# A change to a kernel

A Trainium2 kernel in raw Bass for eight cores. Each change is traced through the code before it is run; then its result is given, and at the end why.

## The reference

~~~python
import numpy as np
import jax
import jax.numpy as jnp
def _softmax(x, axis=-1):
    return jax.nn.softmax(x, axis=axis)
def _gelu(x):
    return jax.nn.gelu(x, approximate=True)
def _silu(x):
    return jax.nn.silu(x)
def _sigmoid(x):
    return jax.nn.sigmoid(x)
def _layernorm(x, axis=-1, eps=1e-5):
    m = jnp.mean(x, axis=axis, keepdims=True)
    v = jnp.var(x, axis=axis, keepdims=True)
    return (x - m) / jnp.sqrt(v + eps)
def _scatter_add(tgt, idx, src, axis=0):
    return tgt.at[idx].add(src)
def _segment_sum(src, seg, n):
    return jax.ops.segment_sum(src, seg, n)
kernel_name = 'mk_seq_postln_d1_jaxref_1024_2afbf0'
def setup_inputs(seed: int = 0):
    np.random.seed(seed)
    _w = jnp.asarray
    def _L0_attn_setup():
        import jax, jax.numpy as jnp
        import numpy as np
        EPS = 1e-06
        N_HEADS = 16
        def elu_feature_map(x):
            return jax.nn.elu(x) + 1.0
        key = jax.random.key(seed)
        ks = jax.random.split(key, 5)
        B, S, D = (4, 4096, 1024)
        scale = 1.0 / np.sqrt(D)
        x = jax.random.normal(ks[0], (B, S, D), dtype=jnp.float32)
        Wq = jax.random.normal(ks[1], (D, D), dtype=jnp.float32) * scale
        Wk = jax.random.normal(ks[2], (D, D), dtype=jnp.float32) * scale
        Wv = jax.random.normal(ks[3], (D, D), dtype=jnp.float32) * scale
        Wo = jax.random.normal(ks[4], (D, D), dtype=jnp.float32) * scale
        return {'x': x, 'Wq': Wq, 'Wk': Wk, 'Wv': Wv, 'Wo': Wo}
    _L0_attn_in = _L0_attn_setup()
    def _L0_ffn_setup():
        import jax, jax.numpy as jnp
        import numpy as np
        DIM = 1024
        HIDDEN = 3072
        SCALE = 1.0 / 127.0
        def _dequant(w_int, dtype):
            return w_int.astype(dtype) * jnp.asarray(SCALE, dtype)
        key = jax.random.key(seed)
        k_x, k_g, k_u, k_d = jax.random.split(key, 4)
        x = jax.random.normal(k_x, (4, 2048, DIM), dtype=jnp.float32)
        w_gate = jax.random.randint(k_g, (HIDDEN, DIM), -127, 128, dtype=jnp.int32)
        w_up = jax.random.randint(k_u, (HIDDEN, DIM), -127, 128, dtype=jnp.int32)
        w_down = jax.random.randint(k_d, (DIM, HIDDEN), -127, 128, dtype=jnp.int32)
        return {'x': x, 'w_gate': w_gate, 'w_up': w_up, 'w_down': w_down}
    _L0_ffn_in = _L0_ffn_setup()
    _d = {
        "L0_attn_x": _L0_attn_in["x"],
        "L0_attn_Wq": _L0_attn_in["Wq"],
        "L0_attn_Wk": _L0_attn_in["Wk"],
        "L0_attn_Wv": _L0_attn_in["Wv"],
        "L0_attn_Wo": _L0_attn_in["Wo"],
        "L0_ffn_w_gate": _L0_ffn_in["w_gate"],
        "L0_ffn_w_up": _L0_ffn_in["w_up"],
        "L0_ffn_w_down": _L0_ffn_in["w_down"],
    }
    _x0 = _d["L0_attn_x"]
    _d["L0_attn_x"] = jax.random.normal(jax.random.fold_in(jax.random.key(seed), 1), (16, 2048, 1024), dtype=_x0.dtype)
    del _x0
    return _d
def reference(L0_attn_x, L0_attn_Wq, L0_attn_Wk, L0_attn_Wv, L0_attn_Wo, L0_ffn_w_gate, L0_ffn_w_up, L0_ffn_w_down):
    def _L0_attn_ref(x, Wq, Wk, Wv, Wo):
        import jax, jax.numpy as jnp
        import numpy as np
        EPS = 1e-06
        N_HEADS = 16
        def elu_feature_map(x):
            return jax.nn.elu(x) + 1.0
        B, S, D = x.shape
        H = N_HEADS
        hd = D // H
        q = (x @ Wq.T).reshape(B, S, H, hd)
        k = (x @ Wk.T).reshape(B, S, H, hd)
        v = (x @ Wv.T).reshape(B, S, H, hd)
        q = elu_feature_map(q)
        k = elu_feature_map(k)
        KV = jnp.einsum('bshd,bshe->bhde', k, v)
        out = jnp.einsum('bshd,bhde->bshe', q, KV)
        k_sum = k.sum(axis=1)
        z = jnp.einsum('bshd,bhd->bsh', q, k_sum)[..., None]
        out = out / (z + EPS)
        out = out.reshape(B, S, D)
        return out @ Wo.T
    def _L0_ffn_ref(x, w_gate, w_up, w_down):
        import jax, jax.numpy as jnp
        import numpy as np
        DIM = 1024
        HIDDEN = 3072
        SCALE = 1.0 / 127.0
        def _dequant(w_int, dtype):
            return w_int.astype(dtype) * jnp.asarray(SCALE, dtype)
        wg = _dequant(w_gate, x.dtype)
        wu = _dequant(w_up, x.dtype)
        wd = _dequant(w_down, x.dtype)
        gate = jnp.einsum('bsd,hd->bsh', x, wg)
        up = jnp.einsum('bsd,hd->bsh', x, wu)
        h = jax.nn.silu(gate) * up
        return jnp.einsum('bsh,dh->bsd', h, wd)
    x = L0_attn_x
    x = _layernorm(x + _L0_attn_ref(x, L0_attn_Wq, L0_attn_Wk, L0_attn_Wv, L0_attn_Wo), axis=-1)
    x = _layernorm(x + _L0_ffn_ref(x, L0_ffn_w_gate, L0_ffn_w_up, L0_ffn_w_down), axis=-1)
    return x
~~~

## The kernel

This version passes the check below. Parts that the changes do not touch are left out, as marked.

~~~python
import contextlib
import numpy as np
import concourse.bass as bass
import concourse.mybir as mybir
from concourse.bass_utils import run_bass_kernel_spmd
F32 = mybir.dt.float32
BF16 = mybir.dt.bfloat16
I32 = mybir.dt.int32
AF = mybir.ActivationFunctionType
ALU = mybir.AluOpType
AXX = mybir.AxisListType.X
NCORES = 8
SEQ = 2048
NSEQ = 2
D = 1024
KT = 8
H = 16
HD = 64
FF = 3072
NM = 24
NPAIR = NM // 2
TOKENS = NSEQ * SEQ
NTILE = TOKENS // 512
NCH = TOKENS // 128
SCH = SEQ // 128
NPASS = 4
CPP = NCH // NPASS
UNITS = 2 * NPAIR
INV127 = 1.0 / 127.0
EPS_ATTN = 1e-6
EPS_LN = 1e-5
A11, A22, SUM_D, SUM_R, SUM_T, DIF_L, DIF_R = range(7)
class Signals:
# ... lines 34 to 41 left out
    def then_inc(self, inst, name, key, by=1):
        inst.then_inc(self.sem(name), by)
        self.now[name] += by
        self.counts[name, key] = self.now[name]
    def wait_all(self, eng, name):
        self.sem(name)
        if self.now[name]:
            self.wait_ge(eng, name, ("all", self.now[name]))
    def wait_ge(self, eng, name, key):
        value = key[1] if isinstance(key, tuple) and key[0] == "all" else self.counts.get((name, key), 1)
        covered = self.passed.setdefault(id(eng), {})
        if covered.get(name, 0) < value:
# ... lines 54 to 61 stand in the diff
        order += [("K", SCH + i), ("V", SCH + i)]
        if i == 0:
            order.append(("S", 0))
# ... lines 65 to 69 left out
    for i in range(SCH):
        order.append(("Q", SCH + i))
        if i == 0:
            order.append(("S", 1))
        if i in WO_A3:
# ... lines 75 to 87 stand in the diff
STAGE = (("D", 0), ("O", 0), ("O", 1), ("D", 1), ("O", 2), ("D", 2), ("O", 3), ("D", 3),
         ("O", 4), ("D", 4), ("O", 5), ("T", 0), ("D", 5), ("O", 6), ("T", 1), ("O", 7),
# ... lines 90 to 93 left out
def emit(counts):
# ... lines 95 to 97 left out
    xt_hbm = nc.dram_tensor("xt", [NTILE, 128, KT * 512], F32, kind="ExternalInput")
    w_hbm = {n: nc.dram_tensor(n + "_t", [KT, 128, D], F32, kind="ExternalInput")
             for n in ("wk", "wv", "wq", "wo")}
    gu_hbm = nc.dram_tensor("gu", [UNITS, 128, 2048], I32, kind="ExternalInput")
    wd_hbm = nc.dram_tensor("wdi", [NM // 4, 128, 4 * D], I32, kind="ExternalInput")
    out_hbm = nc.dram_tensor("out", [TOKENS, D], F32, kind="ExternalOutput")
    gus_hbm = nc.dram_tensor("gus", [UNITS, 128, 7 * 512], BF16)
    kvwo_hbm = nc.dram_tensor("kvwo", [NSEQ, KT, 128, D], BF16)
    q_hbm = nc.dram_tensor("qs", [NCH, 128, D], BF16)
    with contextlib.ExitStack() as ctx:
        E = ctx.enter_context
        S = Signals(nc, ctx, counts)
        @contextlib.contextmanager
        def overlay():
            with contextlib.ExitStack() as st:
                yield lambda *a: st.enter_context(nc.sbuf_tensor(*a))
        with overlay() as A:
            wk = A("wk", [128, KT, D], BF16)
            wv = A("wv", [128, KT, D], BF16)
            wo = A("wo", [128, KT, D], BF16)
        with overlay() as A:
# ... lines 119 to 138 stand in the diff
            v_tm = A("v_tm", [128, 4, D], BF16)
        ln1T = E(nc.sbuf_tensor("ln1T", [128, KT, 1024], BF16))
        with overlay() as A:
            kvbd0 = A("kvbd0", [128, KT, 128], BF16)
            k_early = A("k_early", [128, 4, D], BF16)
# ... lines 144 to 155 left out
        tmp_u = E(nc.sbuf_tensor("tmp_u", [128, 6, 512], F32))
        tmp_g = E(nc.sbuf_tensor("tmp_g", [128, 6, 512], F32))
# ... lines 158 to 164 stand in the diff
        eps = E(nc.sbuf_tensor("eps", [128, 1], F32))
        stats = E(nc.sbuf_tensor("stats", [128, 8, 8], F32))
        ps0 = E(nc.psum_tensor("ps0", [128, 1024], F32))
# ... lines 168 to 170 left out
        xT = ([xT03[:, t, :, :] for t in range(4)] + [xT45[:, t, :, :] for t in range(2)]
# ... lines 172 to 180 left out
        gu_banks = (bank_a, bank_b, bank_c, bank_e)
        t_of = {"b11": ln1T[:, 0:4, 0:512], "b22": ln1T[:, 4:8, 512:1024],
# ... lines 183 to 189 stand in the diff
            return k_early[:, c - 4, :] if 4 <= c < 8 else k_tm[:, c % 4, :]
        def o_bank(P, k):
            if P == 0:
                return ring_bank("O", k) if ("O", k) in RING_POS else ps0
            return (ps2, ps3)[k % 2]
# ... lines 195 to 201 stand in the diff
            return (ps1, ps0)[k % 2]
        def kvwo_of(P, pair):
# ... lines 204 to 208 left out
        def tensor_program(t):
            def ring_free(kind, key):
                n = RING_POS[kind, key]
# ... lines 212 to 245 stand in the diff
                                      w[:, j, hl * 512:(hl + 1) * 512],
                                      start=(j == 0), stop=(j == KT - 1))
                S.then_inc(mm, done, c)
            def kv_product(c):
# ... lines 250 to 256 stand in the diff
                    mm = t.matmul(ps0[:, p * 128:(p + 1) * 128],
                                  v_tm[:, c % 4, p * 128:(p + 1) * 128],
                                  k_slot(c)[:, p * 128:(p + 1) * 128],
                                  start=(c % SCH == 0 and p % 4 == 0),
                                  stop=(c % SCH == SCH - 1), skip_group_check=True)
                S.then_inc(mm, "kv_prod", c)
            def kv_wo(s, p):
                ring_free("W", (s, p))
                S.wait_ge(t, "kvbd_made", s)
                S.wait_ge(t, "wo_ld", s)
                for hl in range(2):
                    mm = t.matmul(ring_bank("W", (s, p))[:, hl * 512:(hl + 1) * 512],
                                  kvbd[s][:, p, :], wos[s][:, p, hl * 512:(hl + 1) * 512],
                                  start=True, stop=True)
                S.then_inc(mm, "w_prod", (s, p))
            def k_sum(s):
# ... lines 273 to 275 left out
                for hl in range(2):
                    mm = t.matmul(ring_bank("S", s)[:, hl * 512:(hl + 1) * 512], ones[:],
                                  ksum_acc[:, hl * 512:(hl + 1) * 512], start=True, stop=True)
                S.then_inc(mm, "s_prod", s)
            def o_proj(P, k):
# ... lines 281 to 298 left out
                for p in range(KT):
                    w = kvwo_of(P, p)
                    for hl in range(2):
                        mm = t.matmul(bank[:, hl * 512:(hl + 1) * 512],
# ... lines 303 to 306 left out
            def bank_ready(P, pair, m, mat):
# ... lines 308 to 319 left out
                elif P == 0:
                    if m in ("m3", "m2", "m1"):
                        for kind, key in RING[-3:]:
                            S.wait_ge(t, FREED[kind], key)
# ... lines 324 to 334 left out
            def gate_up(P, pair):
                if pair == 0:
                    for k in range(4):
                        S.wait_ge(t, "t_sum", (P, k))
# ... lines 339 to 345 stand in the diff
                            S.wait_ge(t, "c3", (P, pair, mat))
                        elif m == "m4":
# ... lines 348 to 350 left out
                        first = m in ("m3", "m2", "m1", "m6")
                        for j in range(4):
                            mm = t.matmul(gu_banks[b][mat],
# ... lines 354 to 358 left out
                        S.then_inc(mm, m, (P, pair, mat))
            def down(P, k):
# ... lines 361 to 365 left out
                elif k == 1:
                    S.wait_ge(t, "c22", (P, NPAIR - 1, 1))
                else:
                    S.wait_ge(t, "d_sum", (P, k - 2))
                for m in range(NM):
                    if k == 0 and m == 0:
                        S.wait_ge(t, "h11", (P, NPAIR - 2))
                        S.wait_ge(t, "h22", (P, NPAIR - 2))
                        S.wait_ge(t, "h21", (P, NPAIR - 2))
                    if k == 0 and m == NM - 2:
                        S.wait_ge(t, "h11", (P, NPAIR - 1))
                        S.wait_ge(t, "h22", (P, NPAIR - 1))
                        S.wait_ge(t, "h21", (P, NPAIR - 1))
                    if P == 0 and k == 0 and m % 4 == 0:
                        S.wait_ge(t, f"wd_ld{m // 4}", 0)
                    for hl in range(2):
                        mm = t.matmul(bank[:, hl * 512:(hl + 1) * 512],
                                      h[:, m, k * 128:(k + 1) * 128],
# ... lines 384 to 404 stand in the diff
                project("V", SCH + i, wv, "v_proj")
# ... lines 406 to 422 left out
            for P in range(NPASS):
                for pair in range(NPAIR):
                    gate_up(P, pair)
                for what, k in STAGE:
                    if what == "D":
                        down(P, k)
                    elif what == "O" and P + 1 < NPASS:
                        o_proj(P + 1, k)
# ... lines 431 to 447 stand in the diff
            def query_inverse(i):
                zs, zi = zr[:, i % 2, 0, :], zr[:, i % 2, 1, :]
# ... lines 450 to 460 stand in the diff
                    S.wait_ge(v, "v_proj", NCH - 1)
# ... lines 462 to 464 left out
                acc = ps0[:].rearrange("p (c d) -> p c d", c=KT)
# ... lines 466 to 482 stand in the diff
                    S.then_inc(v.tensor_scalar(st[:, 2:3], st[:, 0:1], -1.0 / D, None, ALU.mult),
                               f"{what}_nm", key)
                    S.wait_ge(v, f"{what}_nm", key)
                    S.then_inc(v.tensor_tensor(st[:, 3:4], st[:, 2:3], st[:, 2:3], ALU.mult),
                               f"{what}_msq", key)
                    return
                S.wait_ge(v, f"{what}_msq", key)
                S.wait_ge(v, f"{what}_sq", key)
# ... lines 491 to 572 left out
            def ff_h12(P, pair):
                S.wait_ge(v, "silu12", (P, pair))
                S.wait_ge(v, "c12", (P, pair, 1))
                if pair == 0:
                    if P > 0:
                        S.wait_ge(v, "d_proj", (P - 1, 7))
                    else:
# ... lines 580 to 583 left out
                        S.wait_ge(v, f"qT{(NCH - 2) % 2}", NCH - 2)
                        S.wait_ge(v, f"qT{(NCH - 1) % 2}", NCH - 1)
                        S.wait_ge(v, "z_sum", NCH - 1)
                S.then_inc(v.tensor_tensor(h[:, 2 * pair, 512:1024], bank_a[1], silu[:, 0, :],
                                           ALU.mult), "h12", (P, pair))
            def ff_h21(P, pair):
# ... lines 590 to 597 stand in the diff
                    unit_sums(UNITS_A1[c])
            for i in range(SCH):
                if i > 0:
# ... lines 601 to 607 stand in the diff
                if i in O_A2:
                    o_residual(0, O_A2[i])
# ... lines 610 to 617 stand in the diff
                if k is not None:
# ... lines 619 to 628 left out
            for P in range(NPASS):
                for pair in range(NPAIR):
# ... lines 631 to 637 left out
                    ff_h12(P, pair)
# ... lines 639 to 645 stand in the diff
                    elif what == "O" and P + 1 < NPASS:
# ... lines 647 to 650 left out
        def scalar_program(a):
            def key_exp(c):
                S.wait_ge(a, "k_proj", c)
# ... lines 654 to 661 stand in the diff
                    S.wait_ge(a, "kv_prod", c - 4)
                S.then_inc(a.activation(v_tm[:, c % 4, :], ring_bank("V", c)[:], AF.Copy),
                           "v_copied", c)
            def query_exp(i):
# ... lines 666 to 675 stand in the diff
                    S.wait_ge(a, "zq", SCH - 1)
                S.then_inc(a.activation(ksum[:], ring_bank("S", s)[:], AF.Copy), "ksum_bc", s)
            def kvwo_evict(s, p):
                S.wait_ge(a, "w_prod", (s, p))
                S.then_inc(a.activation(wos[s][:, p, :], ring_bank("W", (s, p))[:], AF.Copy),
                           "w_evicted", (s, p))
            def inv_std(what, key, st):
                S.wait_ge(a, f"{what}_var", key)
                S.wait_ge(a, "eps_set", 0)
                S.then_inc(a.activation(st[:, 5:6], st[:, 4:5], AF.Ln, bias=eps[:]),
                           f"{what}_log", key)
                S.wait_ge(a, f"{what}_log", key)
                S.then_inc(a.activation(st[:, 6:7], st[:, 5:6], AF.Exp, scale=-0.5),
                           f"{what}_rstd", key)
                S.wait_ge(a, f"{what}_rstd", key)
                S.then_inc(a.activation(st[:, 7:8], st[:, 2:3], AF.Copy, scale=st[:, 6:7]),
# ... lines 692 to 706 left out
            def o_norm(P, k):
                st = stats[:, k % 4, :]
                inv_std("o", (P, k), st)
                S.then_inc(a.activation(ln1_of(P, k), x_f[:, k % 2, :], AF.Identity,
                                        scale=st[:, 6:7], bias=st[:, 7:8]), "o_normed", (P, k))
            def d_norm(P, k):
# ... lines 713 to 717 left out
                S.then_inc(a.activation(dres[:, k % 2, :], dres[:, k % 2, :], AF.Identity,
                                        scale=st[:, 6:7], bias=st[:, 7:8]), "d_normed", (P, k))
                S.wait_ge(a, "d_normed", (P, k))
                tok = (P * CPP + k) * 128
# ... lines 722 to 748 left out
            def ff_silu21(P, pair):
# ... lines 750 to 752 left out
                S.then_inc(a.activation(silu[:, 1, :], bank_b[0], AF.Silu, scale=INV127),
                           "silu21", (P, pair))
            def ff_silu22(P, pair):
# ... lines 756 to 758 left out
                S.then_inc(a.activation(silu[:, 2, :], tmp_g[:, Y, :], AF.Silu, scale=INV127),
                           "silu22", (P, pair))
            def ff_silu11(P, pair):
                S.wait_ge(a, "c11", (P, pair, 0))
                if pair > 0:
# ... lines 764 to 769 stand in the diff
                value_copy(c)
# ... lines 771 to 813 left out
        def gpsimd_program(p):
            def slab(dst, src, name):
                S.wait_all(p, name)
                S.then_inc(p.dma_start(dst, src), name, 0, 16)
            def x_tile(n):
# ... lines 819 to 831 stand in the diff
                else:
                    S.wait_ge(p, "q_proj", NCH - 1)
                slab(wd[:, 4 * g:4 * g + 4, :].rearrange("p a b -> p (a b)"), wd_hbm[g],
                     f"wd_ld{g}")
            def key_sum(c):
                S.wait_ge(p, "k_feat", c)
                if c % SCH == 0:
                    if c > 0:
                        S.wait_ge(p, "s_prod", 0)
                    S.then_inc(p.tensor_copy(ksum_acc[:], k_slot(c)), "k_summed", c)
                else:
                    S.wait_ge(p, "k_summed", c - 1)
                    S.then_inc(p.tensor_tensor(ksum_acc[:], ksum_acc[:], k_slot(c),
                                               ALU.add), "k_summed", c)
            def query_z(i):
                S.wait_ge(p, "ksum_bc", i // SCH)
                S.wait_ge(p, "q_feat", i)
                if 0 < i <= SCH:
                    S.wait_ge(p, "z_sum", i - 1)
                elif i > SCH:
# ... lines 852 to 859 stand in the diff
                zi = zr[:, i % 2, 1, :]
                S.then_inc(p.tensor_tensor(q3, q3, zi.unsqueeze(2).broadcast_to([128, H, HD]),
# ... lines 862 to 868 left out
            def ff_fsum(P, pair, mat):
# ... lines 870 to 872 left out
                S.then_inc(p.tensor_tensor(w[:, F, :], w[:, F, :], w[:, DIFF, :], ALU.add),
                           "fsum", (P, pair, mat))
            def ff_h11(P, pair):
                S.wait_ge(p, "silu11", (P, pair))
                S.wait_ge(p, "c11", (P, pair, 1))
                S.then_inc(p.tensor_tensor(h[:, 2 * pair, 0:512], tmp_u[:, F, :], silu[:, 3, :],
                                           ALU.mult), "h11", (P, pair))
# ... lines 880 to 887 stand in the diff
            for c in range(SCH):
                if c == 6:
# ... lines 890 to 904 stand in the diff
                elif i == 2:
# ... lines 906 to 909 left out
                    query_z(i - 1)
# ... lines 911 to 923 stand in the diff
            query_z(NCH - 1)
            query_norm(NCH - 2)
            query_norm(NCH - 1)
            for P in range(NPASS):
                for pair in range(NPAIR):
                    if P == 0 and pair < 6:
# ... lines 930 to 945 stand in the diff
                    S.wait_ge(y, f"q_st{i % 2}", i - 2)
                S.wait_all(y, f"qT{i % 2}")
                S.then_inc(y.dma_start(qT[:, i % 2, :, :], q_slot(i), transpose=True),
# ... lines 949 to 954 left out
            def kvwo_store(s, p):
                S.wait_ge(y, "w_evicted", (s, p))
                S.wait_all(y, f"kvwo_st{p % 2}")
                S.then_inc(y.dma_start(kvwo_hbm[s, p], wos[s][:, p, :]),
                           f"kvwo_st{p % 2}", (s, p), 16)
# ... lines 960 to 989 left out
            def ln1_turn(P, k):
                S.wait_ge(y, "o_normed", (P, k))
                if P > 0:
                    S.wait_ge(y, "m7", (P - 1, NPAIR - 1, 1))
                elif k == 0:
                    S.wait_ge(y, "kv_prod", NCH - 1)
                    S.wait_ge(y, "k_summed", NCH - 1)
# ... lines 997 to 999 left out
            def gu_load(P, pair):
                for mat in range(2):
                    slot = pair % 2 * 2 + mat
# ... lines 1003 to 1016 stand in the diff
            for c in UNITS_A1:
                unit_store(UNITS_A1[c])
            for i in range(SCH):
                if i >= 2:
# ... lines 1021 to 1027 stand in the diff
                    o_loads(0, i - 10)
                if i - 1 in O_A2:
                    o_loads(0, O_A2[i - 1] + 2)
# ... lines 1031 to 1038 stand in the diff
                if i - 1 in WO_A3:
                    kvwo_store(1, WO_A3[i - 1])
                k = O_A3.get(i - 2)
                if k is not None:
# ... lines 1043 to 1051 stand in the diff
            query_store(NCH - 2)
# ... lines 1053 to 1059 stand in the diff
                    o_loads(P + 1, 0)
                    o_loads(P + 1, 1)
# ... lines 1062 to 1075 left out
def build_program():
    counts = {}
    emit(counts)
# ... lines 1079 to 1085 stand in the diff
           L0_ffn_w_gate, L0_ffn_w_up, L0_ffn_w_down):
    X = np.ascontiguousarray(np.asarray(L0_attn_x))
# ... lines 1088 to 1110 left out
~~~

## The check

Each version is built for the chip and then run in the instruction-level simulator with its race detector on. The run must end, and the outputs must be finite and agree with the reference within bounds. A version can fail by a data race, a semaphore race, a deadlock, NaN or inf, wrong values, a read of memory that it has not written, or a refusal by the build. The simulator fills memory that was never written with NaN and refuses most reads of bytes that still belong to an earlier tile.

## Change 1, to the kernel above

~~~diff
--- before.py
+++ after.py
@@ -54,8 +54,8 @@
             covered[name] = value
             eng.wait_ge(self.sem(name), value)
 def projection_ring():
-    order = [("K", 0), ("K", 1), ("K", 2), ("K", 4), ("K", 5), ("K", 6),
-             ("V", 0), ("V", 1), ("V", 2), ("V", 4), ("V", 5), ("V", 6), ("V", 7)]
+    order = [("K", 0), ("K", 1), ("K", 2), ("K", 4), ("K", 5), ("K", 6), ("K", 7)]
+    order += [("V", c) for c in range(8)]
     for c in range(8, SCH):
         order += [("K", c), ("V", c)]
     for i in range(SCH):
@@ -75,13 +75,14 @@
             order.append(("W", (1, WO_A3[i])))
     return order
 WO_A2 = {i: i - 2 for i in range(2, 10)}
-WO_A3 = {i: i - 4 for i in range(4, 12)}
+WO_A3 = {i: i - 8 for i in range(8, 16)}
 O_A2 = {12: 0, 14: 1}
 O_A3 = {2: 2, 4: 3, 6: 4, 8: 5, 10: 6, 12: 7}
 T_A3 = {10: 0, 12: 1, 14: 2, 15: 3}
-UNITS_A1 = {c: c - 9 for c in range(9, SCH)}
-UNITS_A2 = {i: 7 + i for i in range(SCH)}
-UNITS_A3 = {0: 23}
+EARLY_UNITS = [4, 5, 6, 7, 8, 9, 10, 11, 0, 1, 2, 3]
+UNITS_A1 = {c: EARLY_UNITS[c - 9] for c in range(9, SCH)}
+UNITS_A2 = {3 * n + 1: EARLY_UNITS[7 + n] for n in range(5)}
+FLY = 6
 RING = projection_ring()
 RING_POS = {what: n for n, what in enumerate(RING)}
 FREED = {"K": "k_feat", "V": "v_copied", "Q": "q_feat", "S": "ksum_bc", "W": "w_evicted", "O": "o_sum"}
@@ -119,20 +120,19 @@
             wo_b = A("wo_b", [128, KT, D], BF16)
             kvbd1 = A("kvbd1", [128, KT, 128], BF16)
             q_ext1 = A("q_ext1", [128, 2, D], BF16)
-            zq_ext = A("zq_ext", [128, D], F32)
+            zq_ext = A("zq_ext", [128, H, HD + 1], F32)
+            neg1 = A("neg1", [128, D], F32)
         h = E(nc.sbuf_tensor("h", [128, NM, 1024], BF16))
         with overlay() as A:
             xT03 = A("xT03", [128, 4, KT, 512], BF16)
             wq = A("wq", [128, KT, D], BF16)
         wd = E(nc.sbuf_tensor("wd", [128, NM, D], BF16))
         with overlay() as A:
-            prep = A("prep", [128, 3, 9, 512], BF16)
-        with overlay() as A:
             kvwo_r = A("kvwo_r", [128, 7, D], BF16)
         gu_ring = E(nc.sbuf_tensor("gu_ring", [128, 4, 7 * 512], BF16))
         with overlay() as A:
             xT45 = A("xT45", [128, 2, KT, 512], BF16)
-            q_ext0 = A("q_ext0", [128, 2, D], BF16)
+            neg0 = A("neg0", [128, D], F32)
         tsum = E(nc.sbuf_tensor("tsum", [128, 5, 4, 512], BF16))
         with overlay() as A:
             k_tm = A("k_tm", [128, 4, D], BF16)
@@ -158,7 +158,7 @@
         with overlay() as A:
             kvwo_l = A("kvwo_l", [128, D], BF16)
         q_tm = E(nc.sbuf_tensor("q_tm", [128, 3, D], BF16))
-        zq = E(nc.sbuf_tensor("zq", [128, D], F32))
+        zq = E(nc.sbuf_tensor("zq", [128, H, HD + 1], F32))
         ksum = E(nc.sbuf_tensor("ksum", [128, D], BF16))
         ones = E(nc.sbuf_tensor("ones", [128, 128], F32))
         zr = E(nc.sbuf_tensor("zr", [128, 2, 2, H], F32))
@@ -183,7 +183,7 @@
                 "sum_d": tsum[:, 0, :, :], "diff": tsum[:, 1, :, :], "dif_l": tsum[:, 2, :, :],
                 "sum_t": tsum[:, 3, :, :], "sum_r": tsum[:, 4, :, :]}
         def ring_bank(kind, key):
-            if (kind, key) in (("K", 3), ("K", 7), ("V", 3)):
+            if (kind, key) == ("K", 3):
                 return ps0
             return (ps1, ps2, ps3)[RING_POS[kind, key] % 3]
         def k_slot(c):
@@ -195,7 +195,9 @@
         def q_slot(i):
             if i % 5 < 3:
                 return q_tm[:, i % 5, :]
-            return (q_ext0 if i < SCH else q_ext1)[:, i % 5 - 3, :]
+            return k_early[:, i % 5 - 1, :] if i < SCH else q_ext1[:, i % 5 - 3, :]
+        def unit_blocks(u):
+            return gu_ring[:, u % 4, :].rearrange("p (b c) -> p b c", b=7)
         def zq_slot(i):
             return zq_ext if i >= SCH and i % 2 else zq
         def d_bank(k):
@@ -212,34 +214,31 @@
                 if n >= 3:
                     was, of = RING[n - 3]
                     S.wait_ge(t, FREED[was], (0, of) if was == "O" else of)
-            def head(kind, first, w, done):
+            def head():
                 for j in range(KT):
-                    if kind == "V":
-                        S.wait_ge(t, f"wv_ld{j}", 0)
-                    else:
-                        S.wait_ge(t, f"x{first // 4}_ld{j}", 0)
-                        S.wait_ge(t, f"wk_ld{j}", 0)
-                    for c in range(first, first + 4):
-                        if j == 0 and kind == "V":
-                            S.wait_ge(t, "k_feat", c + 4)
-                        elif j == 0 and first == 4:
-                            S.wait_ge(t, "k_feat", c - 4)
+                    S.wait_ge(t, f"x0_ld{j}", 0)
+                    S.wait_ge(t, f"wk_ld{j}", 0)
+                    for c in range(4):
                         for hl in range(2):
-                            mm = t.matmul(ring_bank(kind, c)[:, hl * 512:(hl + 1) * 512],
-                                          xT[first // 4][:, j, c % 4 * 128:(c % 4 + 1) * 128],
-                                          w[:, j, hl * 512:(hl + 1) * 512],
+                            mm = t.matmul(ring_bank("K", c)[:, hl * 512:(hl + 1) * 512],
+                                          xT[0][:, j, c * 128:(c + 1) * 128],
+                                          wk[:, j, hl * 512:(hl + 1) * 512],
                                           start=(j == 0), stop=(j == KT - 1))
                         if j == KT - 1:
-                            S.then_inc(mm, done, c)
+                            S.then_inc(mm, "k_proj", c)
             def project(kind, c, w, done):
                 tile, tok = c // 4, (c % 4) * 128
-                if tile > 1:
+                if tile == 1:
+                    S.wait_ge(t, f"x1_ld{tok // 256}", 0)
+                elif tile > 1:
                     S.wait_ge(t, f"xT{tile}_ld", 0)
                 if kind == "Q":
                     S.wait_ge(t, "wq_ld", 0)
                 ring_free(kind, c)
                 bank = ring_bank(kind, c)
                 for j in range(KT):
+                    if kind == "V" and c == 0:
+                        S.wait_ge(t, f"wv_ld{j}", 0)
                     for hl in range(2):
                         mm = t.matmul(bank[:, hl * 512:(hl + 1) * 512],
                                       xT[tile][:, j, tok:tok + 128],
@@ -250,7 +249,7 @@
                 S.wait_ge(t, "k_feat", c)
                 S.wait_ge(t, "v_copied", c)
                 if c == 0:
-                    S.wait_ge(t, "v_copied", 3)
+                    S.wait_ge(t, "k_feat", 3)
                 if c == SCH:
                     S.wait_ge(t, "kvbd_made", 0)
                 for p in range(KT):
@@ -339,7 +338,13 @@
                 for m, b, block, operand in PRODUCTS:
                     for mat in range(2):
                         slot = pair % 2 * 2 + mat
-                        S.wait_ge(t, f"gu_ld{slot}", (P, pair))
+                        u = 2 * pair + mat
+                        if P == 0 and pair >= FLY and m == "m3":
+                            S.wait_ge(t, f"fly_a{slot}", u)
+                        elif P == 0 and (pair < 2 or pair >= FLY):
+                            S.wait_ge(t, f"unit_sum{slot}", u)
+                        else:
+                            S.wait_ge(t, f"gu_ld{slot}", (P, pair))
                         if m in ("m3", "m2", "m1", "m6"):
                             bank_ready(P, pair, m, mat)
                         elif m == "m5":
@@ -384,21 +389,16 @@
                                       wd[:, m, hl * 512:(hl + 1) * 512],
                                       start=(m == 0), stop=(m == NM - 1))
                 S.then_inc(mm, "d_proj", (P, k))
-            head("K", 0, wk, "k_proj")
-            head("K", 4, wk, "k_proj")
-            head("V", 0, wv, "v_proj")
+            head()
             for c in range(4, 8):
+                project("K", c, wk, "k_proj")
+            for c in range(8):
                 project("V", c, wv, "v_proj")
-                if c < 6:
-                    kv_product(2 * c - 8)
-                    kv_product(2 * c - 7)
-                else:
-                    kv_product(c - 2)
+                if c > 0:
+                    kv_product(c - 1)
             for c in range(8, SCH):
                 project("K", c, wk, "k_proj")
                 project("V", c, wv, "v_proj")
-                if c == 8:
-                    kv_product(6)
                 kv_product(c - 1)
             for i in range(SCH):
                 project("K", SCH + i, wk, "k_proj")
@@ -431,17 +431,11 @@
         def vector_program(v):
             def key_feature(c):
                 S.wait_ge(v, "k_exp", c)
-                S.then_inc(v.tensor_scalar_min(k_slot(c), k_slot(c), 1.0),
-                           "k_min", c)
-                S.wait_ge(v, "k_min", c)
                 S.then_inc(v.scalar_tensor_tensor(k_slot(c), ring_bank("K", c)[:], 0.0,
                                                   k_slot(c), ALU.max, ALU.add),
                            "k_feat", c)
             def query_feature(i):
                 S.wait_ge(v, "q_exp", i)
-                S.then_inc(v.tensor_scalar_min(q_slot(i), q_slot(i), 1.0),
-                           "q_min", i)
-                S.wait_ge(v, "q_min", i)
                 S.then_inc(v.scalar_tensor_tensor(q_slot(i), ring_bank("Q", i)[:], 0.0,
                                                   q_slot(i), ALU.max, ALU.add),
                            "q_feat", i)
@@ -450,11 +444,8 @@
                 S.wait_ge(v, "zq", i)
                 if i >= 2:
                     S.wait_ge(v, "q_norm", i - 2)
-                S.then_inc(v.tensor_reduce(zs, zq_slot(i)[:].rearrange("p (h e) -> p h e", h=H),
-                                           AXX, ALU.add), "z_sum", i)
+                S.then_inc(v.tensor_reduce(zs, zq_slot(i)[:], AXX, ALU.add), "z_sum", i)
                 S.wait_ge(v, "z_sum", i)
-                S.then_inc(v.tensor_scalar_add(zs, zs, EPS_ATTN), "z_eps", i)
-                S.wait_ge(v, "z_eps", i)
                 S.then_inc(v.reciprocal(zi, zs), "z_inv", i)
             def make_kvbd(s):
                 if s == 1:
@@ -466,17 +457,18 @@
                 v.tensor_copy(kvbd[s][0:64, :, 0:64], acc[0:64, :, 0:64])
                 S.then_inc(v.tensor_copy(kvbd[s][64:128, :, 64:128], acc[64:128, :, 64:128]),
                            "kvbd_made", s)
-            def unit_sums(u):
-                b = prep[:, u % 3, :, :]
-                S.wait_ge(v, f"unit_ld{u % 3}", u)
-                if u >= 3:
-                    S.wait_ge(v, f"unit_st{u % 3}", u - 3)
-                v.tensor_tensor(b[:, 4, :], b[:, 2, :], b[:, 3, :], ALU.add)
-                v.tensor_tensor(b[:, 5, :], b[:, 1, :], b[:, 3, :], ALU.add)
-                v.tensor_tensor(b[:, 6, :], b[:, 2, :], b[:, 0, :], ALU.add)
-                v.tensor_tensor(b[:, 7, :], b[:, 1, :], b[:, 2, :], ALU.subtract)
-                S.then_inc(v.tensor_tensor(b[:, 8, :], b[:, 0, :], b[:, 3, :], ALU.subtract),
-                           "unit_sum", u)
+            def unit_sums(u, fly=False):
+                b = unit_blocks(u)
+                S.wait_ge(v, f"fly_a{u % 4}" if fly else f"unit_ld{u % 4}", u)
+                S.wait_ge(v, f"fly_b{u % 4}" if fly else f"unit_half{u % 4}", u)
+                v.tensor_tensor(b[:, SUM_D:SUM_R + 1, :], b[:, A11:DIF_L + 1:DIF_L, :],
+                                b[:, A22:A22 + 1, :].broadcast_to([128, 2, 512]), ALU.add)
+                S.then_inc(v.tensor_tensor(b[:, SUM_T, :], b[:, A11, :], b[:, DIF_R, :],
+                                           ALU.add), "unit_part", u)
+                S.wait_ge(v, "unit_part", u)
+                S.then_inc(v.tensor_tensor(b[:, DIF_L:DIF_R + 1, :], b[:, DIF_L:DIF_R + 1, :],
+                                           b[:, A11:A22 + 1, :], ALU.subtract),
+                           f"unit_sum{u % 4}", u)
             def moments(what, key, slot, first):
                 st = stats[:, slot, :]
                 if first:
@@ -590,8 +582,9 @@
                 S.wait_ge(v, "silu21", (P, pair))
                 S.then_inc(v.tensor_tensor(h[:, 2 * pair + 1, 0:512], bank_b[1], silu[:, 1, :],
                                            ALU.mult), "h21", (P, pair))
+            S.then_inc(v.memset(eps[:], EPS_LN), "eps_set", 0)
             S.then_inc(v.memset(ones[:], 1.0), "ones_set", 0)
-            S.then_inc(v.memset(eps[:], EPS_LN), "eps_set", 0)
+            S.then_inc(v.memset(zq[:, :, HD:HD + 1], EPS_ATTN), "zq_set", 0)
             for c in range(SCH):
                 key_feature(c)
                 if c in UNITS_A1:
@@ -601,7 +594,8 @@
                     query_feature(i - 1)
                 if i == 1:
                     make_kvbd(0)
-                unit_sums(UNITS_A2[i])
+                if i in UNITS_A2:
+                    unit_sums(UNITS_A2[i])
                 key_feature(SCH + i)
                 if i > 0:
                     query_inverse(i - 1)
@@ -610,8 +604,9 @@
                     moments("o", (0, O_A2[i]), O_A2[i] % 4, False)
             for i in range(SCH):
                 query_feature(SCH + i - 1)
-                if i in UNITS_A3:
-                    unit_sums(UNITS_A3[i])
+                if i == 0:
+                    S.wait_ge(v, "v_proj", NCH - 1)
+                    S.then_inc(v.memset(zq_ext[:, :, HD:HD + 1], EPS_ATTN), "zq_set", 1)
                 if i == 1:
                     make_kvbd(1)
                 k = O_A3.get(i - 1)
@@ -639,7 +634,11 @@
                     ff_e1(P, pair, 1)
                     ff_h21(P, pair)
                     ff_c11(P, pair, 0)
+                    if P == 0 and FLY <= pair + 1 < NPAIR:
+                        unit_sums(2 * pair + 2, fly=True)
                     ff_c11(P, pair, 1)
+                    if P == 0 and FLY <= pair + 1 < NPAIR:
+                        unit_sums(2 * pair + 3, fly=True)
                 for what, k in STAGE:
                     if what == "D":
                         d_residual(P, k)
@@ -654,8 +653,14 @@
                 if c >= 8:
                     S.wait_ge(a, "kv_prod", c - 4)
                     S.wait_ge(a, "k_summed", c - 4)
-                S.then_inc(a.activation(k_slot(c), ring_bank("K", c)[:], AF.Exp),
-                           "k_exp", c)
+                if c > 0:
+                    S.wait_ge(a, "k_exp", c - 1)
+                if c > SCH:
+                    S.wait_ge(a, "q_exp", c - SCH - 1)
+                S.then_inc(a.activation(neg0[:], ring_bank("K", c)[:], AF.Relu, scale=-1.0),
+                           "k_neg", c)
+                S.wait_ge(a, "k_neg", c)
+                S.then_inc(a.activation(k_slot(c), neg0[:], AF.Exp, scale=-1.0), "k_exp", c)
             def value_copy(c):
                 S.wait_ge(a, "v_proj", c)
                 if c >= 4:
@@ -666,10 +671,19 @@
                 S.wait_ge(a, "q_proj", i)
                 if i >= 5:
                     S.wait_ge(a, f"qT{(i - 5) % 2}", i - 5)
-                if i in (SCH + 3, SCH + 4):
+                if i >= SCH:
                     S.wait_ge(a, "v_proj", NCH - 1)
-                S.then_inc(a.activation(q_slot(i), ring_bank("Q", i)[:], AF.Exp),
-                           "q_exp", i)
+                elif i == 3:
+                    S.wait_ge(a, "k_summed", 7)
+                neg = neg0 if i < SCH else neg1
+                if i > SCH:
+                    S.wait_ge(a, "q_exp", i - 1)
+                elif i < SCH:
+                    S.wait_ge(a, "k_exp", SCH + i)
+                S.then_inc(a.activation(neg[:], ring_bank("Q", i)[:], AF.Relu, scale=-1.0),
+                           "q_neg", i)
+                S.wait_ge(a, "q_neg", i)
+                S.then_inc(a.activation(q_slot(i), neg[:], AF.Exp, scale=-1.0), "q_exp", i)
             def ksum_copy(s):
                 S.wait_ge(a, "s_prod", s)
                 if s == 1:
@@ -764,6 +778,8 @@
                     S.wait_ge(a, "h11", (P, pair - 1))
                 S.then_inc(a.activation(silu[:, 3, :], tmp_g[:, F, :], AF.Silu, scale=INV127),
                            "silu11", (P, pair))
+            S.wait_ge(a, "eps_set", 0)
+            a.activation(stats[:, 0, 0:1], eps[:], AF.Exp)
             for c in range(8):
                 key_exp(c)
             for c in range(8):
@@ -819,13 +835,30 @@
                 slab(xT[n].rearrange("p a b -> p (a b)"), xt_hbm[n], f"xT{n}_ld")
             def matrix(dst, name):
                 slab(dst[:], w_hbm[name][:].rearrange("j p d -> p j d"), f"{name}_ld")
-            def unit_load(u):
-                if u >= 3:
-                    S.wait_ge(p, f"unit_st{u % 3}", u - 3)
-                    S.wait_ge(p, "unit_sum", u - 3)
-                S.wait_all(p, f"unit_ld{u % 3}")
-                S.then_inc(p.dma_start(prep[:, u % 3, 0:4, :].rearrange("p a b -> p (a b)"),
-                                       gu_hbm[u]), f"unit_ld{u % 3}", u, 16)
+            def unit_load(u, before):
+                if before is not None:
+                    S.wait_ge(p, f"unit_st{u % 4}", before)
+                    S.wait_ge(p, f"unit_sum{u % 4}", before)
+                b = unit_blocks(u)
+                S.wait_all(p, f"unit_half{u % 4}")
+                S.then_inc(p.dma_start(b[:, DIF_L:DIF_R + 1, :].rearrange("p a b -> p (a b)"),
+                                       gu_hbm[u, :, 0:1024]), f"unit_half{u % 4}", u, 16)
+                S.wait_all(p, f"unit_ld{u % 4}")
+                S.then_inc(p.dma_start(b[:, A11:A22 + 1, :].rearrange("p a b -> p (a b)"),
+                                       gu_hbm[u, :, 1024:2048]), f"unit_ld{u % 4}", u, 16)
+            def fly_load(pair):
+                for mat in range(2):
+                    u = 2 * pair + mat
+                    b = unit_blocks(u)
+                    S.wait_ge(p, "m7", (0, pair - 2, mat))
+                    if pair >= FLY + 2:
+                        S.wait_ge(p, f"unit_st{u % 4}", u - 4)
+                    S.wait_all(p, f"fly_a{u % 4}")
+                    S.then_inc(p.dma_start(b[:, A11:A22 + 1, :].rearrange("p a b -> p (a b)"),
+                                           gu_hbm[u, :, 1024:2048]), f"fly_a{u % 4}", u, 16)
+                    S.wait_all(p, f"fly_b{u % 4}")
+                    S.then_inc(p.dma_start(b[:, DIF_L:DIF_R + 1, :].rearrange(
+                        "p a b -> p (a b)"), gu_hbm[u, :, 0:1024]), f"fly_b{u % 4}", u, 16)
             def down_load(g):
                 if g < 4:
                     S.wait_ge(p, "q_proj", SCH - 1)
@@ -852,8 +885,11 @@
                     S.wait_ge(p, "z_sum", i - 2)
                 if i >= SCH:
                     S.wait_ge(p, "v_proj", NCH - 1)
-                S.then_inc(p.tensor_tensor(zq_slot(i)[:], q_slot(i), ksum[:], ALU.mult),
-                           "zq", i)
+                S.wait_ge(p, "zq_set", 1 if i > SCH else 0)
+                S.then_inc(p.tensor_tensor(zq_slot(i)[:, :, 0:HD],
+                                           q_slot(i).rearrange("p (h e) -> p h e", h=H),
+                                           ksum[:].rearrange("p (h e) -> p h e", h=H),
+                                           ALU.mult), "zq", i)
             def query_norm(i):
                 S.wait_ge(p, "z_inv", i)
                 q3 = q_slot(i).rearrange("p (h e) -> p h e", h=H)
@@ -880,8 +916,10 @@
             for j in range(KT):
                 slab(xT[0][:, j, :], xt_hbm[0, :, j * 512:(j + 1) * 512], f"x0_ld{j}")
                 slab(wk[:, j, :], w_hbm["wk"][j], f"wk_ld{j}")
-            for j in range(KT):
-                slab(xT[1][:, j, :], xt_hbm[1, :, j * 512:(j + 1) * 512], f"x1_ld{j}")
+            for n in range(2):
+                slab(xT[1][:, :, n * 256:(n + 1) * 256],
+                     xt_hbm[1].rearrange("p (a b) -> p a b", a=KT)[:, :, n * 256:(n + 1) * 256],
+                     f"x1_ld{n}")
             for j in range(KT):
                 slab(wv[:, j, :], w_hbm["wv"][j], f"wv_ld{j}")
             x_tile(2)
@@ -890,15 +928,16 @@
                     x_tile(3)
                 elif c == 8:
                     matrix(wq, "wq")
-                elif c == 10:
+                elif c == 11:
                     x_tile(4)
                 elif c == 14:
                     x_tile(5)
                 key_sum(c)
-                if c == 7:
-                    unit_load(0)
-                elif c >= 8:
-                    unit_load(c - 7)
+                if c in (6, 7, 8):
+                    unit_load(EARLY_UNITS[c - 6], None)
+                elif c >= 9:
+                    n = c - 6
+                    unit_load(EARLY_UNITS[n], EARLY_UNITS[n - 4] if n >= 4 else None)
             for i in range(SCH):
                 if i == 0:
                     matrix(wo, "wo")
@@ -911,13 +950,15 @@
                 key_sum(SCH + i)
                 if i > 0:
                     query_norm(i - 1)
-                if 9 + i < UNITS:
-                    unit_load(9 + i)
-            S.wait_ge(p, "k_proj", NCH - 1)
-            S.wait_all(p, "wo_ld")
-            S.then_inc(p.dma_start(wo_b[:], w_hbm["wo"][:].rearrange("j p d -> p j d")),
-                       "wo_ld", 1, 16)
+                if i in (4, 7):
+                    n = 10 + (i - 4) // 3
+                    unit_load(EARLY_UNITS[n], EARLY_UNITS[n - 4])
             for i in range(SCH):
+                if i == 2:
+                    S.wait_ge(p, "k_proj", NCH - 1)
+                    S.wait_all(p, "wo_ld")
+                    S.then_inc(p.dma_start(wo_b[:], w_hbm["wo"][:].rearrange("j p d -> p j d")),
+                               "wo_ld", 1, 16)
                 query_z(SCH + i - 1)
                 if i > 0:
                     query_norm(SCH + i - 2)
@@ -930,16 +971,18 @@
                         down_load(pair)
                     if pair > 0:
                         ff_h11(P, pair - 1)
+                    if P == 0 and FLY <= pair + 1 < NPAIR:
+                        fly_load(pair + 1)
                     ff_h22(P, pair)
                     ff_fsum(P, pair, 0)
                     ff_fsum(P, pair, 1)
                 ff_h11(P, NPAIR - 1)
         def sync_program(y):
             def unit_store(u):
-                S.wait_ge(y, "unit_sum", u)
-                S.wait_all(y, f"unit_st{u % 3}")
-                S.then_inc(y.dma_start(gus_hbm[u], prep[:, u % 3, 2:9, :].rearrange(
-                    "p a b -> p (a b)")), f"unit_st{u % 3}", u, 16)
+                S.wait_ge(y, f"unit_sum{u % 4}", u)
+                S.wait_all(y, f"unit_st{u % 4}")
+                S.then_inc(y.dma_start(gus_hbm[u], gu_ring[:, u % 4, :]), f"unit_st{u % 4}",
+                           u, 16)
             def query_turn(i):
                 S.wait_ge(y, "q_norm", i)
                 if i >= 2:
@@ -1003,14 +1046,13 @@
                     u = 2 * pair + mat
                     if pair >= 2:
                         S.wait_ge(y, "m7", (P, pair - 2, mat))
-                    elif P == 0:
-                        for r in range(3):
-                            S.wait_ge(y, f"unit_st{(UNITS - 3 + r) % 3}", UNITS - 3 + r)
                     elif pair == 0:
                         S.wait_ge(y, "o_proj", (P, 7))
                     else:
                         S.wait_ge(y, "m7", (P - 1, NPAIR - 1, mat))
-                    S.wait_ge(y, f"unit_st{u % 3}", u)
+                    S.wait_ge(y, f"unit_st{u % 4}", u)
+                    if P == 0 and pair < 4:
+                        S.wait_ge(y, f"unit_st{u % 4}", u - 4)
                     S.wait_all(y, f"gu_ld{slot}")
                     S.then_inc(y.dma_start(gu_ring[:, slot, :], gus_hbm[u]), f"gu_ld{slot}",
                                (P, pair), 16)
@@ -1021,7 +1063,8 @@
                     query_turn(i - 2)
                 if i >= 3:
                     query_store(i - 3)
-                unit_store(UNITS_A2[i])
+                if i in UNITS_A2:
+                    unit_store(UNITS_A2[i])
                 if i - 1 in WO_A2:
                     kvwo_store(0, WO_A2[i - 1])
                 if i in (10, 11):
@@ -1031,8 +1074,6 @@
             for i in range(SCH):
                 query_turn(SCH + i - 2)
                 query_store(SCH + i - 3)
-                if i in UNITS_A3:
-                    unit_store(UNITS_A3[i])
                 if i == 1:
                     ln1_turn(0, 0)
                     ln1_turn(0, 1)
@@ -1043,9 +1084,6 @@
                     ln1_turn(0, k)
                     if k + 2 < CPP:
                         o_loads(0, k + 2)
-                if i == 3:
-                    gu_load(0, 0)
-                    gu_load(0, 1)
             query_turn(NCH - 2)
             query_store(NCH - 3)
             query_turn(NCH - 1)
@@ -1053,7 +1091,14 @@
             query_store(NCH - 1)
             for P in range(NPASS):
                 for pair in range(2, NPAIR):
-                    gu_load(P, pair)
+                    if P > 0 or pair < FLY:
+                        gu_load(P, pair)
+                    elif pair > FLY:
+                        unit_store(2 * pair - 2)
+                        unit_store(2 * pair - 1)
+                if P == 0:
+                    unit_store(UNITS - 2)
+                    unit_store(UNITS - 1)
                 if P + 1 < NPASS:
                     kvwo_load(P + 1)
                     gu_load(P + 1, 1)
@@ -1079,7 +1124,7 @@
     return emit(counts)
 def _gu_units(wg, wu):
     both = np.stack([wg, wu]).reshape(2, NPAIR, 2, 128, 2, 4, 128)
-    blocks = [both[:, :, r, :, c] for r, c in ((0, 1), (1, 0), (0, 0), (1, 1))]
+    blocks = [both[:, :, r, :, c] for r, c in ((1, 0), (0, 1), (0, 0), (1, 1))]
     img = np.stack(blocks)
     return np.ascontiguousarray(img.transpose(2, 1, 5, 0, 4, 3)).reshape(UNITS, 128, 2048)
 def kernel(L0_attn_x, L0_attn_Wq, L0_attn_Wk, L0_attn_Wv, L0_attn_Wo,
~~~

### Trace

1. The diff, hunk by hunk.
- Ring order: K3 alone sits in ps0; K7 and V3 join the ring of ps1/ps2/ps3.
- `WO_A3` moves to i=8..15; the unit tables shrink to 12 early units; `FLY = 6`.
- Buffers: `prep` and `q_ext0` go; `neg0` sits in the xT45 overlay, `neg1` in the wo_b overlay; `zq` and `zq_ext` become [128,16,65] F32.
- `q_slot` takes `k_early` slots 2 and 3 for first-sequence i%5 = 3, 4.
- Tensor: `head` covers only K0..3; new waits `x1_ld0/1`, `wv_ld{j}`, `fly_a`, `unit_sum{slot}`.
- Vector: the min is dropped, `unit_sums` works in gu_ring, EPS comes from a memset column.
- Scalar: Relu(-x), then Exp(-neg).
- Pool: half-unit loads, `fly_load`, a later wo_b load.
- Sync: unit stores from gu_ring, altered `gu_load` waits.
- Host: block order (1,0),(0,1),(0,0),(1,1).

2. Feature algebra. elu(x)+1 = exp(min(x,0)) + max(x,0). neg = relu(-x) = -min(x,0), and Exp(scale=-1) gives exp(min(x,0)). The `scalar_tensor_tensor` then adds max(x,0). It reads one PSUM input and one SBUF input, which is legal. The values hold.

3. PSUM ring. Positions: K0=0, K1=1, K2=2, K4=3, K5=4, K6=5, K7=6, V0=7 to V7=14, K8=15. The tensor order is head K0..3, K4..7, V0..7 with kv_product(c-1), then K8, V8. K4 waits for K0's `k_feat`. This matches the ring order. K3 in ps0 is shared with kv_product(0), which now waits `k_feat` 3; earlier products into ps0 do not exist. With start at p%4==0 on c=0, both halves of ps0 are cleared per bank. V3 no longer uses ps0. Closed by `S.wait_ge(t, "k_feat", 3)`.

4. Scalar order: key_exp 0..7, then value_copy 0..7. V0 (position 7) needs position 4 (K5) freed; no cycle. In the second sequence K(16+i) and Q order lies partly in unseen lines. The new wait on the K side for c>16 is `q_exp` c-17, and on the Q side `k_exp` 16+i. The scalar stream must run key_exp(16+i), then query_exp(i), as the ring order K, V, Q suggests. Scalar is in-order, so the waits target earlier instructions in that order.

5. WO_A3 at 8..15. `o_proj` for pass 0 uses kvwo of sequence 0, so W(1,p) is needed only from pass 2. The store follows at i-1 in WO_A3: for i=15, i-1=14, storing p=6. Does p=7 (WO_A3[15]) still get stored? Formerly the last key was 11, stored at i=12. Now key 15 needs i=16, which `range(SCH)` does not reach. The visible post-loop lines are query_turn(NCH-2), query_store(NCH-3), query_turn(NCH-1), `query_store(NCH-2)`, an unseen stretch between, then query_store(NCH-1). Old WO_A3 ended at 11, so no trailing store was needed before. The listing marks lines 1053 to 1059 as standing in the diff; after `query_store(NCH-2)` at 1052 comes hunk line 1053, `query_store(NCH - 1)`. So numbers run 1043-1051 in the diff, 1052 printed, 1053 `query_store(NCH - 1)`, 1054 `for P`. Every post-loop line is printed, and none stores (1,7).

6. Is kvwo_hbm[1,7] then unwritten when read? `kvwo_store` is the only visible writer: `y.dma_start(kvwo_hbm[s, p], wos[s][:, p, :])`. kvwo_load (unseen) loads for P+1 in passes; with NPASS=4 and NSEQ=2, passes 2 and 3 need s=1. The only calls shown are WO_A2's `kvwo_store(0, ...)` and `kvwo_store(1, WO_A3[i - 1])`. Does the diff's loop have another call? Hunk context at 1074 goes from `query_store(SCH + i - 3)` to `if i == 1`, then line 1039 `if i - 1 in WO_A3`. No other. But the printed numbers need a check on the tail of that loop. 7. Line numbers settle the tail: 1043 to 1045 are `ln1_turn`, `if k + 2`, `o_loads`; 1046 to 1048 are the removed `gu_load` block; 1049 to 1051 are the query turns and store. After 1059 the code is inside `for P`; lines 1062 to 1075 are left out. Nothing earlier needed a trailing (1,7) store, since the former last key, 11, was stored at trip 12.

8. Does a wait on the missing store hang? `counts.get((name, key), 1)` returns 1 for an absent key, so such a wait on `kvwo_st1` passes after other stores. No deadlock or build error arises from it. The body of kvwo_load is left out; `kvwo_l` (1 × D) plus `kvwo_r` (7 × D) hold all eight pair blocks, so a load of (1,7) for pass 2 is strongly implied. That block of `kvwo_hbm` has no printed writer.

9. Unit sums. Raw DIF_L holds A21 and DIF_R holds A12, from the host order (1,0),(0,1). The slice 0:6:5 names A11 and A21: adding A22 gives SUM_D and SUM_R. SUM_T = A11+A12; the final subtraction gives A21-A11 and A12-A22. The old formulas agree. `unit_part` is awaited before the in-place overwrite.

10. Ring of units. Slot 0 sees 4, 8, 0; slot 3 sees 7, 11, 3. Load n=8 (unit 0, c=14) waits store and sum of unit 8, summed at c=13. Load n=11 (i=7) waits unit 11, summed at A2 i=1. Pair 2's `gu_load` of unit 4 waits `m7` (0,0) and `unit_st` of unit 0. No cycle appears.

11. Fly units. `fly_load(6)` waits `m7` (0,4); pair 8 also waits the store of unit 12, issued at sync's pair 7. m3 needs only a raw block, and the later products wait for `unit_sum`. The last stores, 22 and 23, follow the loop. These counts close.

12. Aliases. xT45 (16384 B) plus neg0 (4096 B) equals tsum's 20480 B. neg1 lies in the former wv, and query_exp waits `v_proj` NCH-1 for i >= 16. query_exp(3) overwrites K6 in k_early; `k_summed` 7 covers Pool, and `q_proj` 3 follows kv_product(6) on TensorE, whose matmuls complete in order, as the Trainium skill's TensorE page states. What overlays k_early (lines 144 to 155) is left out, so its longer life cannot be judged.

13. zq. The column HD is set to EPS once, and the products write 0:HD, so the 65-wide reduction includes EPS. `zq_set` 1 is required from i=17, the first odd use of zq_ext.

14. Forecast. The certain printed fault is the lost `kvwo_store(1, 7)`: the key 15 is looked up as i-1 within range(16). The load of pass 2's last pair block should bring NaN from untouched DRAM, and the output projection should spread it to every column. It would show as NaN; an unseen read check could instead name it an unwritten read. The k_early alias is the less certain rival.

Verdict before the run: it produces NaN or inf (chance of passing: 6 in 100).

### Result

The version produced NaN or inf.

~~~text
NonfiniteError: kvwo has 131072 nan elements, 100%
~~~

## Trying a fix

Steps 5 to 8 found it: the 131072 NaN elements of `kvwo` are one [128, 1024] block, fitting `kvwo_hbm[1, 7]`. The repair must let its store run. Trips 7 to 14 keep the delay, and the last `i - 1` lookup at trip 15 reaches key 14.

~~~diff
--- before.py
+++ after.py
@@ -76,5 +76,5 @@
     return order
 WO_A2 = {i: i - 2 for i in range(2, 10)}
-WO_A3 = {i: i - 8 for i in range(8, 16)}
+WO_A3 = {i: i - 7 for i in range(7, 15)}
 O_A2 = {12: 0, 14: 1}
 O_A3 = {2: 2, 4: 3, 6: 4, 8: 5, 10: 6, 12: 7}
~~~

All eight second-sequence stores now fall on trips 8 to 15, and the ring is derived from the same table. Every product still follows the load of `wo_b` at trip 2. A second fault may have been hidden: after pass 0, `gu_load(1, 1)` rewrites slots 2 and 3 without waiting for the stores of units 22 and 23. It may rest only on order within a DMA ring; the left-out alias of `k_early` also remains a risk. Chance of passing: 68 in 100.

The patched version passed the check.

The run confirms that the missing store was the only fault that the check reports; the patched version was not run on a chip. The patch cures it. It gives up one trip of the delay for each sequence-1 product. One store call after the loop would be another place to mend and would keep keys 8 to 15. No race was reported over slots 2 and 3, but that hunk was not tested alone.

## Why change 1 failed

The rule is that each block must be stored before it is loaded. It comes from the code's round trip through `kvwo_hbm`; the check's NaN fill makes a breach visible. Before the change the keys ended at 11, so the lagging lookup served the last pair at trip 12. On a chip the load would bring whatever DRAM held, and output from sequence 1 would be wrong (not run).

The trace in hindsight. Step 5 decided it, with the lookup that stops at 14. Steps 6 and 7 found no other printed call that stores pair 7, and step 8 used the default of 1 to exclude a hang.

Step 8's reading of `kvwo_load` rested on left-out lines; the size of the block in the message supports it. Step 14 left open whether the report would be NaN or an unwritten read; it was NaN. It also foresaw NaN in the projection's output, while the message names `kvwo` itself.

Step 4 guessed at partly unseen scalar order, and step 12 left the `k_early` overlay unjudged. The patched version keeps that alias and passes, which settles the doubt for the simulator only.

Step 5 is false where it puts an unseen stretch before `query_store(NCH - 1)`, which its own line count then corrects. Its "Every post-loop line is printed" holds only up to `for P`, since lines 1062 to 1075 are left out, as step 7 says.

To carry over. When a schedule table's keys move toward the end of a loop that looks them up with a lag, such as `i - 1 in WO_A3`, run the last trip by hand and check that the final key is still served in the loop or after it.
